# A change to a kernel

A Trainium2 kernel in raw Bass. Each change is traced through the code before it is run; then its result is given, and at the end why.

## The inputs

From the reference program:

~~~python
kernel_name = 'mk_gnn_resnorm_d2_gnn_r8_7e2000'
~~~

The reference program's inputs, by name, type and shape:

~~~text
x: float32 [12500, 256]
src: int32 [200000]
dst: int32 [200000]
edge_attr_4: float32 [200000, 4]
edge_attr_8: float32 [200000, 8]
L0_gnn_W: float32 [256, 256]
L0_gnn_att_src: float32 [4, 64]
L0_gnn_att_dst: float32 [4, 64]
L0_gnn_bias: float32 [256]
L0_gnn_skip_W: float32 [256, 256]
L1_gnn_w1_s: float32 [64, 64]
L1_gnn_w1_v: float32 [64, 64]
L1_gnn_wsc_s: float32 [64, 64]
L1_gnn_wsc_v: float32 [64, 64]
L1_gnn_w2_s: float32 [128, 64]
L1_gnn_w2_v: float32 [128, 64]
L1_gnn_fc_w1: float32 [8, 64]
L1_gnn_fc_w2: float32 [64, 64]
L1_gnn_fc_w3: float32 [64, 256]
L1_gnn_g_s: float32 [64]
L1_gnn_g_v: float32 [64]
~~~

## The kernel

This version passes the check below. Parts that the changes do not touch are left out, as marked.

~~~python
from contextlib import ExitStack
import numpy as np
import concourse.bass as bass
from concourse import mybir
F32 = mybir.dt.float32
BF16 = mybir.dt.bfloat16
I32 = mybir.dt.int32
U16 = mybir.dt.uint16
ALU = mybir.AluOpType
ACT = mybir.ActivationFunctionType
AX = mybir.AxisListType
RMAX = bass.bass_isa.ReduceOp.max
ds = bass.ds
P = 128
NO_NODE = 1 << 20
GROUP = 4
PAIR = 2
CHUNK = 7
TURN = 4
def sizes(n_nodes, n_edges):
    nb = -(-n_nodes // (P * 2 * CHUNK)) * 2 * CHUNK
    ew = -(-n_edges // P)
    t = -(-(ew + nb - 1) // P) * P
    return nb, nb * P, ew, t
def wait(eng, s, value):
    if not (isinstance(value, int) and value <= 0):
        eng.wait_ge(s, value)
def wait_apart(eng, s, value):
    if not (isinstance(value, int) and value <= 0):
        eng.wait_ge(s, value)
        eng.nop(nofuse=True)
def landed(g, slot, dmas=1):
    return dmas * (16 // TURN * g + 16 - 16 // TURN * slot)
def steps(eng, n, lead, tail, step):
    first, last = 2 * TURN, (n - lead) // TURN * TURN
    for g in range(-lead, first):
        step(g, g % TURN, lambda v: 0 <= v < n)
    with eng.Fori(first // TURN, last // TURN) as i:
        for slot in range(TURN):
            step(i * TURN + slot, slot, lambda v: True)
    for g in range(last, n + tail):
        step(g, g % TURN, lambda v: 0 <= v < n)
def kernel_body(nc, x, xT, edges_sd, window_ends, ea8, ea4, W, WT, att_src, att_dst, bias, skip_W,
                                w1_s, w1_v, wsc_s, wsc_v, w2_s, w2_v, fc_w1, fc_w2, fc_w3, g_s, g_v, out,
                                n_nodes, n_edges):
    NB, NP, EW, T = sizes(n_nodes, n_edges)
    D = x.shape[1]
    H, C = att_src.shape
    MUL = w1_s.shape[0]
    NBAS = fc_w1.shape[0]
    HW = D + H
    WR = D + 4
    OR = D + 1
    NG, NU, NC = T // GROUP, T // PAIR, T // P
    NQ = -(-NC // 4)
    SLOPE, EPS = 0.2, 1e-5
    S8, S64 = float(1 / np.sqrt(float(NBAS))), float(1 / np.sqrt(float(MUL)))
    INV_SQRT3 = 0.5773502691896258
    assert NP <= 1 << 16 and D == 256 and H * C == D and MUL == C == 64 and NBAS == 8 and NB <= P and D == 4 * MUL
    def dram(name, shape, dt):
        return nc.dram_tensor(name, shape, dt).ap()
# ... lines 62 to 66 left out
    ZERO = -(-(NP + P) // (NG * 32))
    part = [dram(f"part{k}", [NG * 32 * ZERO, OR], F32) for k in range(GROUP)]
    with ExitStack() as ctx:
        def sb(name, shape, dt=F32):
            return ctx.enter_context(nc.sbuf_tensor(name, shape, dt))
        def sem(name):
            return ctx.enter_context(nc.semaphore(name))
        def sems(prefix, names):
            return [sem(f"{prefix}_{n}") for n in names.split()]
        PS = ctx.enter_context(nc.psum_tensor("PS", [P, 8, 512], F32))
        ident = sb("ident", [P, P])
# ... lines 78 to 82 left out
        rank = rank_i[:, :].bitcast(F32)
        rank_b = sb("rank_b", [P, 1], BF16)
        rank_top = sb("rank_top", [P, 1])
        w2m = sb("w2m", [P, 3, MUL])
        gfull = sb("gfull", [P, D])
        srcF = sb("srcF", [P, T])
        valid = sb("valid", [P, T], BF16)
# ... lines 90 to 95 left out
        BIG = NB * 3 * D // 2
        big = sb("big", [P, BIG])
        ACC = BIG - NB * HW
        TABLES = 2 * EW + 2 * T + 4 * NC * P
# ... lines 100 to 103 left out
        ARENA = 10400
        arena = sb("arena", [P, ARENA])
        used = {}
        def cut_of(name, where, limit, n, at=None):
            at = used.get(name, 0) if at is None else at
            used[name] = at + n
            assert used[name] <= limit, (name, used[name], limit)
            return where[:, at:at + n]
        def cut(n, new_stage=False):
            return cut_of("arena", arena, ARENA, n, 0 if new_stage else None)
        def cut_b(n, new_stage=False):
            return cut_of("arena", arena, ARENA, n, B_KEPT if new_stage else None)
        def cut_a(n, new_stage=False):
            return cut_of("big", big, ACC, n, 0 if new_stage else None)
# ... lines 118 to 127 left out
        cnt = cut_a(8)
        two = cut_a(33)
# ... lines 130 to 138 left out
        B_KEPT = used["arena"]
        iota_n = cut(P)
        zeros = cut(ZERO * OR)[0:32, :]
        fc1 = cut(P)[0:2 * NBAS, :]
        fc2 = cut(P)
# ... lines 144 to 148 left out
        sh = cut(TURN * GROUP * 4).rearrange("p (s k d) -> p s k d", s=TURN, k=GROUP)
# ... lines 150 to 181 left out
        wt = cut(TURN * PAIR * WR, True).rearrange("p (s k d) -> p s k d", s=TURN, k=PAIR)
        c_ot = cut(2 * GROUP * P // 2).bitcast(BF16).rearrange("p (s k e) -> p s k e", s=2, k=GROUP)
        mid = cut(2 * PAIR * 6 * MUL).rearrange("p (s k c u) -> p s k c u", s=2, k=PAIR, c=6)
        midT = cut(PAIR * 3 * P).rearrange("p (k c e) -> p k c e", k=PAIR, c=3)
        oT_sb = cut(5 * P).rearrange("p (j e) -> p j e", j=5)
        o_sb = cut(PAIR * D).rearrange("p (k d) -> p k d", k=PAIR)
        same = cut(TURN * PAIR * P).rearrange("p (s k e) -> p s k e", s=TURN, k=PAIR)
        o_cmb = cut(TURN * PAIR * OR).rearrange("p (s k d) -> p s k d", s=TURN, k=PAIR)
        evs = cut(PAIR * 3 * MUL).rearrange("p (k d u) -> p k d u", k=PAIR, d=3)
        c_src = cut(GROUP * P // 2).bitcast(U16)
        turned = cut(PAIR * 3 * MUL).rearrange("p (k d u) -> p k d u", k=PAIR, d=3)
        evt = cut(PAIR * MUL).rearrange("p (k u) -> p k u", k=PAIR)
        c_d = sb("c_d", [P, TURN, PAIR])
        c_idx = sb("c_idx", [P, TURN, PAIR], I32)
        c_sh = sb("c_sh", [P, TURN, PAIR, 3])
        Y_BANK, T_BANK, O_BANK, OT_BANK, SUM_BANK = (0, 1), (2, 3), 4, (5, 6), 7
        oT = PS[:, 5:7, :].rearrange("p b n -> p (b n)")[:, P:6 * P].rearrange("p (j e) -> p j e", j=5)
        OT_S, OT_A, OT_D = 0, 1, (3, 2, 4)
        o_s = PS[:, T_BANK[1], 3 * P:4 * P]
        o_v = PS[:, O_BANK, :].rearrange("p (j k u) -> p k j u", j=4, k=PAIR)
        counts = PS[:, OT_BANK[1], 2 * P:2 * P + PAIR * 2].rearrange("p (k c) -> p k c", k=PAIR)
        c_num = sb("c_num", [P, TURN, PAIR, 2])
        d_p = cut(TURN * GROUP * OR, True).rearrange("p (s k d) -> p s k d", s=TURN, k=GROUP)
        d_x = cut(TURN * 2 * D).rearrange("p (s d) -> p s d", s=TURN)
# ... lines 206 to 210 left out
        (s_iota, s_zeroed, s_const, s_watt_in, s_w, s_scaled, s_ends, s_tab, s_tabp, s_win, s_watt, s_hwatt) = sems(
            "s", "iota zeroed const watt_in w scaled ends tab tabp win watt hwatt")
# ... lines 213 to 223 left out
         s_bout, s_br, s_bmid, s_blo) = sems(
            "b", "rden t sum skip v m e elu s mv rstd x1 xp xT y out r mid lo")
        s_bin, s_bst = sems("b_in", slots), sems("b_st", slots)
        (s_cy, s_csh, s_csame, s_cix, s_cpr, s_cmid, s_ccnt, s_cnum, s_cmt, s_cmT, s_coT, s_coTsb, s_co, s_cos, s_cov, s_cturn, s_csum, s_ccmb) = sems(
            "c", "y sh same ix pr mid cnt num mt mT oT oTsb o os ov turn sum cmb")
        s_cw, s_add = sems("c_w", slots), sems("c_add", slots)
        s_cin, s_cpa = sems("c_in", "0 1"), sems("c_pa", "0 1")
        (s_dsum, s_ddeg, s_ddn, s_do, s_dsq, s_dms, s_drs, s_dn, s_dz, s_dmv, s_drstd, s_dout) = sems(
# ... lines 232 to 234 left out
        TAB_WINDOWS, TAB_STEPS = 5, 8
        SD_PARTS = 2
        LG_PARTS, LG_SELF = 10, 13
        HUGE, RANGE = 1e30, 60.0
        IN_RANGE = "both rows are clamped to their range where they are built"
        N_W_ATT = 2 + 2 * H
        N_W = 2 + 8 + 3 + 2 * 6 + 4
        NCH = NB // CHUNK
        xv = xT.rearrange("(k p) n -> p k n", p=P)
        x1b = x1_tab.rearrange("(b p) d -> b p d", p=P)
        def one(v, i):
            return v[ds(i, 1)].rearrange("o p d -> (o p) d")
        def when_wide(eng):
            eng.wait_ge(s_flag, 1)
            return eng.If(eng.value_load(wide[:, :], min_val=0, max_val=1) > 0)
        def numbers(eng, row, at, n, below):
            return nc.values_load_multi_w_load_instructions(row[:, ds(at, n)], engines=(eng.engine,), min_val=0,
                                                            max_val=below - 1,
                                                            skip_runtime_bounds_check_because=IN_RANGE)[1]
        @block.sync
        def _(sp):
            loads = [0]
            def load(to, what, done=s_w):
                sp.dma_start(to, what).then_inc(done, 16)
                loads[0] += 1
            sp.dma_start(ends.bitcast(I32), window_ends.rearrange("(o s) w -> o s w", o=1).to_broadcast([NB, 2, EW])
# ... lines 261 to 268 left out
            def load_x(c, s, before):
                wait(sp, s_hps, before)
                sp.dma_start(x_in[:, s, :, :], xv[:, :, ds(c * (CHUNK * P), CHUNK * P)]).then_inc(s_xin[s], 16)
# ... lines 272 to 277 left out
                load(wm[MUL:P, 0, m, MUL:P], v_part)
                load(wm[0:MUL, 1, m, 0:MUL], v_part)
                load(wm[MUL:P, 1, m, MUL:P], v_part)
            load(w2m[:, 0, :], w2_s)
            load(w2m[:, 1, :], w2_v)
            load(w2m[0:MUL, 2, :], w2_v[MUL:2 * MUL, :])
            for i in range(2):
                load(fc1[i * NBAS:(i + 1) * NBAS, i * MUL:(i + 1) * MUL], fc_w1)
                load(fc2[i * MUL:(i + 1) * MUL, i * MUL:(i + 1) * MUL], fc_w2)
# ... lines 287 to 300 left out
            def step_a(g, s, there):
# ... lines 302 to 305 left out
                if there(g):
                    for k in range(GROUP):
                        sp.dma_start(part[k][ds(g * (32 * ZERO), 32 * ZERO), :].rearrange("(p r) d -> p (r d)", p=32),
                                     zeros[:, :]).then_inc(s_zero, 16)
                    wait(sp, s_wev, 6 * (g - 3))
                    sp.dma_start(sh[:, s, :, :], ea4[:, ds(g * GROUP, GROUP), :]).then_inc(s_sh[s], 16)
                n = (s + 1) % TURN
                if there(g + 1):
# ... lines 314 to 347 left out
            def step_c(u, s, there):
                if s % 2 == 0 and there(u + 4):
                    wait(sp, s_cy, u + 2)
                    sp.dma_start(c_ot[:, s // 2, :, :].rearrange("p k e -> p (k e)"), one(ot_tab, u // 2 + 2)
                                 ).then_inc(s_cin[s // 2], 16)
                n = (s + 3) % TURN
                if there(u + 3):
                    w = numbers(sp, window_row, (u + 3) * PAIR, PAIR, EW)
                    wait(sp, s_cmid, u)
                    wait(sp, s_csh, u)
                    for k in range(PAIR):
                        sp.dma_start(wt[:, n, k, :], one(wv, w[k])).then_inc(s_cw[n], 16)
                if s % 2 == 0 and there(u):
                    wait(sp, s_csame, u)
                    sp.dma_start(c_src[:, :],
                                 src_tab[ds(u * PAIR, GROUP), :].rearrange("(o k) e -> o (k e)", o=1
                                                                          ).to_broadcast([P, GROUP * P])
                                 ).then_inc(s_cpa[s // 2], 16)
# ... lines 366 to 369 left out
            def step_d(b, s, there):
                if there(b + 4):
                    wait(sp, s_dsum, b + 1)
                    for k in range(GROUP):
                        sp.dma_start(d_p[:, s, k, :], one(pb[k], b + 4)).then_inc(s_din[s], 16)
                n = (s + 2) % TURN
                if there(b + 2):
                    wait(sp, s_dz, b - 1)
                    sp.dma_start(d_x[:, n, :], one(x1b, b + 2)).then_inc(s_dx[n], 16)
# ... lines 379 to 400 left out
            def store_h(c, s):
                wait_apart(pool, s_hev, 2 * CHUNK * (c + 1))
                pool.dma_start(hv[ds(c, 1)].rearrange("o p k d -> (o p) k d"), h_out[:, s, :, :]
                               ).then_inc(s_hst[s], 16)
# ... lines 405 to 422 left out
            def step_a(g, s, there):
                if there(g):
                    wait_apart(pool, s_idx, g + 1)
                    for k in range(GROUP):
                        wait_apart(pool, s_agg, GROUP * (g - TURN) + k + 1)
                        pool.indirect_dma_start(hg[:, s, k, :], None, h_tab,
                                                bass.IndirectOffsetOnAxis(ap=sidx[:, s, k:k + 1], axis=0)
                                                ).then_inc(s_hg[s], 16)
# ... lines 431 to 450 left out
            def step_c(u, s, there):
                if there(u):
                    wait_apart(pool, s_cix, 2 * (u + 1))
                    for k in range(PAIR):
                        q = s % 2 * PAIR + k
                        wait_apart(pool, s_ccmb, u + 1)
                        wait_apart(pool, s_add[q], 8 * u - 8 * (s % 2))
                        pool.indirect_dma_start(part[q], bass.IndirectOffsetOnAxis(ap=c_idx[:, s, k:k + 1], axis=0),
                                                o_cmb[:, s, k, :], None, compute_op=ALU.add).then_inc(s_add[q], 16)
            steps(pool, NU, 0, 0, step_c)
            ob = out.rearrange("(b p) d -> b p d", p=P)
            def step_d(b, s, there):
                m, n, o = (s - 1) % TURN, (s + 2) % TURN, (s - 3) % TURN
                if there(b - 3):
                    wait_apart(pool, s_dout, 2 * (b - 2))
                    pool.dma_start(one(ob, b - 3), d_out[:, o, :]).then_inc(s_dst[o], 16)
                if there(b):
                    wait(pool, s_dms, b + 1)
                    g.tensor_tensor(d_n[:, s, 4:6], d_n[:, s, 2:4], half[:, 0:2], ALU.pow).then_inc(s_drs, 1)
                if there(b + 2):
                    wait(pool, s_ddeg, b + 3)
                    g.tensor_tensor(d_n[:, n, 1:2], d_n[:, n, 0:1], half[:, 0:1], ALU.pow).then_inc(s_ddn, 1)
                if there(b - 1):
                    wait(pool, s_dmv, 3 * b)
                    g.tensor_tensor(mv[:, m, 3:4], mv[:, m, 2:3], half[:, 0:1], ALU.pow).then_inc(s_drstd, 1)
            steps(pool, NB, 2, 3, step_d)
        @block.scalar
        def _(act):
# ... lines 479 to 481 left out
            def evacuate_h(c, s, stored):
                wait_apart(act, s_hst[s], stored)
                for k in range(CHUNK):
                    wait_apart(act, s_hps, CHUNK * c + k + 1)
                    a.copy(h_out[:, s, k, :], PS[:, k, 0:HW]).then_inc(s_hev, 1)
                    a.copy(logits[:, ds(c * CHUNK + k, 1), 0:2 * H].rearrange("p o j -> p (o j)"),
                           PS[:, k, D:D + 2 * H]).then_inc(s_hev, 1)
# ... lines 489 to 506 left out
            def sources(g, s):
                a.copy(sidx[:, s, :], srcF[:, ds(g * GROUP, GROUP)]).then_inc(s_idx, 1)
            def step_a(g, s, there):
                n, m, o = (s + 1) % TURN, (s - 1) % TURN, (s - 3) % TURN
                def radial_weights(i):
                    wait(act, s_f3, 2 * (g - 3) + i + 1)
                    for k in (2 * i, 2 * i + 1):
                        a.mul(wst[:, o, k, 0:2 * MUL], PS[:, 4 + i, k % 2 * D:k % 2 * D + 2 * MUL],
                              sh[:, o, k, 0:1]).then_inc(s_wev, 1)
                    a.copy(wst[:, o, 2 * i:2 * i + 2, 2 * MUL:D],
                           PS[:, 4 + i, :].rearrange("p (k d) -> p k d", k=2)[:, :, 2 * MUL:D]).then_inc(s_wev, 1)
# ... lines 518 to 537 left out
                if there(g + 1):
                    wait(act, s_otp, g + 2)
                    wait(act, s_otst[n], landed(g - 3, n) if there(g - 3) else 0)
                    wait(act, s_ad, g - 2)
                    a.copy(ots[:, n, :, :], otp).then_inc(s_ots, 1)
            steps(act, NG, 3, 3, step_a)
            def step_b(b, s, there):
# ... lines 545 to 552 left out
                if there(b - 2):
                    maps = PS[:, 3 + s % 2, :].rearrange("p (j m u) -> p j m u", j=2, m=2)
                    wait(act, s_by, b - 1)
                    a.copy(y3[:, ds(b - 2, 1), 0, :].rearrange("p o (j u) -> p (o j) u", j=2), maps[:, :, 0, :])
                    a.copy(b_x1[:, o, D:].rearrange("p (j u) -> p j u", j=2), maps[:, :, 1, :]).then_inc(s_bout, 1)
                if there(b - 1):
                    wait(act, s_bxp, b)
                    wait(act, s_by, b - 2)
                    a.copy(b_x1T[:, m % 2, :, :], PS[:, 2, 0:256].rearrange("p (k n) -> p k n", k=2)).then_inc(s_bxT, 1)
                if there(b - 2):
                    wait(act, s_br, b - 1)
                    a.copy(y3[:, ds(b - 2, 1), 1, :].rearrange("p o d -> p (o d)"), b_r[:, s % 2, :]).then_inc(s_bmid, 1)
            steps(act, NB, 1, 2, step_b)
            act.wait_ge(s_blo, NB)
            for s in range(TURN):
                act.wait_ge(s_bst[s], 16 * len(range(s, NB, TURN)))
            def step_c(u, s, there):
                o = (s - 3) % TURN
                def transposed(k):
                    wait(act, s_coT, u - 1)
                    wait(act, s_cmt, PAIR * (u - 1) + k + 1)
                    a.copy(midT[:, k, :, :], PS[:, T_BANK[k], 0:3 * P].rearrange("p (c e) -> p c e", c=3)
                           ).then_inc(s_cmT, 1)
                if there(u - 2):
                    wait(act, s_coT, u - 1)
                    wait(act, s_co, u - 2)
                    a.copy(oT_sb[:, :, :], oT).then_inc(s_coTsb, 1)
                if there(u - 1):
                    transposed(0)
                    transposed(1)
                if there(u - 3):
                    q = o % 2 * PAIR
                    wait(act, s_ccnt, u - 2)
                    wait(act, s_cix, 2 * (u - 6))
                    a.copy(c_num[:, o, :, :], counts).then_inc(s_cnum, 1)
                    wait_apart(act, s_cnum, u - 2)
                    for k in range(PAIR):
                        wait(act, s_add[q + k], 8 * (u - 3) - 8 * (o % 2) - 16 if there(u - 7) else 0)
                    a.copy(o_cmb[:, o, :, 0:D], PS[:, SUM_BANK, :].rearrange("p (k d) -> p k d", k=PAIR))
                    a.copy(o_cmb[:, o, :, D], c_num[:, o, :, 0]).then_inc(s_ccmb, 1)
                if there(u - 2):
                    wait(act, s_co, u - 1)
                    wait(act, s_csum, u - 2)
                    a.copy(o_sb[:, :, 0:MUL], o_s.rearrange("p (k u) -> p k u", k=PAIR)).then_inc(s_cos, 1)
                if there(u):
                    wait(act, s_cw[s], landed(u, s, PAIR))
                    wait(act, s_cov, u - 3)
                    a.copy(c_sh[:, s, :, :], wt[:, s, :, D + 1:D + 4]).then_inc(s_csh, 1)
            steps(act, NU, 0, 3, step_c)
            def step_d(b, s, there):
                n = (s + 1) % TURN
                if there(b + 1):
                    wait(act, s_do, b + 2)
                    wait(act, s_dms, b - 2)
                    a.activation(d_q[:, n, 0:MUL], d_o[:, n, 0:MUL], ACT.Square, scale=float(1 / np.sqrt(MUL)),
                                 accum_out=d_n[:, n, 6:7])
                    a.activation(d_q[:, n, MUL:D], d_o[:, n, MUL:D], ACT.Square, scale=float(1 / np.sqrt(3 * MUL)),
                                 accum_out=d_n[:, n, 7:8]).then_inc(s_dsq, 1)
            steps(act, NB, 1, 0, step_d)
        @block.tensor
        def _(pe):
            mm = nc.tensor.matmul
            pe.wait_ge(s_const, 1)
            pe.wait_ge(s_tab, TAB_WINDOWS)
            mm(PS[0:NB, 7, 64:65], upper[0:NB, 0:NB], cnt[0:NB, 3:4], start=True, stop=True).then_inc(s_tabp, 1)
            pe.wait_ge(s_tab, TAB_STEPS)
            for c in range(NC):
# ... lines 620 to 633 left out
            def node_maps(c, s, arrived):
                pe.wait_ge(s_xin[s], arrived)
                for k in range(CHUNK):
                    wait(pe, s_hev, 2 * (CHUNK * (c - 1) + k + 1))
                    for j in range(2):
                        last = mm(PS[:, k, 0:D + 2 * H], x_in[:, s, j, k * P:(k + 1) * P], Wx[:, j, :],
                                  start=(j == 0), stop=(j == 1))
                    last.then_inc(s_hps, 1)
# ... lines 642 to 672 left out
                def third_layer():
                    wait(pe, s_h2, g - 2)
                    wait(pe, s_wev, 6 * (g - 3))
                    for k in range(2):
                        for i in range(2):
                            last = mm(PS[:, 4 + i, k * D:(k + 1) * D],
                                      h2[i * MUL:(i + 1) * MUL, o % 2, k * P:(k + 1) * P],
                                      fc3[i * MUL:(i + 1) * MUL, :], start=True, stop=True)
                            if k == 1:
                                last.then_inc(s_f3, 1)
                def sums(k):
                    t = GROUP * (g - 2) + k
                    wait(pe, s_msg, t + 1)
                    wait(pe, s_acc, t - 1)
                    mm(PS[:, 2 + k % 2, 0:HW], oh[:, p, k, :], hg[:, p, k, :], start=True, stop=True).then_inc(s_agg, 1)
# ... lines 688 to 721 left out
            def step_b(b, s, there):
# ... lines 723 to 731 left out
                if there(b + 2):
                    wait(pe, s_bin[n], landed(b + 2, n, 3))
                    wait(pe, s_bv, b + 1)
                    mm(PS[:, n % 2, 0:D], b_xT[:, n, 0, :], skw[:, 0, :], start=True, stop=False)
                    mm(PS[:, n % 2, 0:D], b_xT[:, n, 1, :], skw[:, 1, :], start=False, stop=False)
                    mm(PS[:, n % 2, 0:D], ones[0:1, :], brow[:, :], start=False, stop=True).then_inc(s_bskip, 1)
                if there(b - 1):
                    wait(pe, s_bx1, 2 * b)
# ... lines 740 to 745 left out
            def step_c(u, s, there):
                n, m, o = (s + 1) % TURN, (s - 1) % TURN, (s - 3) % TURN
                def transpose_mid(k):
                    wait(pe, s_cmid, u)
                    wait(pe, s_cmT, PAIR * (u - 2) + k + 1)
                    if k == 1:
                        wait(pe, s_cos, u - 2)
                    for j in range(3):
                        last = nc.tensor.transpose(PS[:, T_BANK[k], j * P:(j + 1) * P],
                                                   mid[:, m % 2, k, 2 * j:2 * j + 2, :].rearrange("p c u -> p (c u)"),
                                                   ident[:, :])
                    last.then_inc(s_cmt, 1)
                def sum_equal():
                    wait(pe, s_cos, u - 2)
                    wait(pe, s_cov, u - 2)
                    wait(pe, s_csame, u - 2)
                    wait(pe, s_ccmb, u - 3)
                    for k in range(PAIR):
                        last = mm(PS[:, SUM_BANK, k * D:(k + 1) * D], same[:, o, k, :], o_sb[:, k, :], start=True,
                                  stop=True)
                    last.then_inc(s_csum, 1)
                def count():
                    wait(pe, s_cnum, u - 3)
                    for k in range(PAIR):
                        eq = same[:, o, k, :].bitcast(BF16)[:, 1::2]
                        mm(counts[:, k, 0:1], eq, valid[:, ds((u - 3) * PAIR + k, 1)], start=True, stop=True)
                        last = mm(counts[:, k, 1:2], eq, rank_b[:, :], start=True, stop=True)
                    last.then_inc(s_ccnt, 1)
                if there(u - 2):
                    wait(pe, s_coTsb, u - 2)
                    wait(pe, s_cnum, u - 3)
                    for row, which, chunk, n_chunks, to in ((0, 0, 0, 1, OT_S), (0, 1, 1, 1, OT_A), (MUL, 1, 1, 2, OT_D[0]),
                                                            (0, 2, 2, 1, OT_D[1])):
                        rows_used = slice(row, P if which == 0 else row + MUL)
                        for k in range(PAIR):
                            if which == 0:
                                wait(pe, s_cmT, PAIR * (u - 1))
                            last = mm(oT[k * MUL:(k + 1) * MUL, to:to + n_chunks, :].rearrange("p j e -> p (j e)"),
                                      w2m[rows_used, which, :],
                                      midT[rows_used, k, chunk:chunk + n_chunks, :].rearrange("p c e -> p (c e)"),
                                      start=True, stop=True, tile_position=(row, k * MUL))
                    last.then_inc(s_coT, 1)
                if there(u + 1):
                    b = numbers(pe, block_row, (u + 1) * PAIR, PAIR, NB)
                if there(u - 1):
                    transpose_mid(0)
                    transpose_mid(1)
                if there(u + 1):
                    if n % 2 == 0:
                        wait(pe, s_cin[n // 2], landed(u + 1, n))
                    wait(pe, s_cmid, u)
                    for k in range(PAIR):
                        for i in (2, 1, 0):
                            last = mm(PS[:, Y_BANK[n % 2], k * D:(k + 1) * D], c_ot[:, n // 2, n % 2 * PAIR + k, :],
                                      y3[:, ds(b[k], 1), i, :].rearrange("p o d -> p (o d)"),
                                      start=(i == 2), stop=(i == 0))
                    last.then_inc(s_cy, 1)
                if there(u - 3):
                    sum_equal()
                    wait(pe, s_coTsb, u - 1 if there(u - 2) else u - 2)
                    count()
                if there(u - 2):
                    wait(pe, s_coTsb, u - 1)
                    wait(pe, s_cmT, PAIR * u if there(u - 1) else PAIR * (u - 1))
                    nc.tensor.transpose(o_s, oT_sb[:, OT_S, :], ident[:, :])
                    wait(pe, s_cov, u - 2)
                    for j, of in enumerate((OT_A,) + OT_D):
                        last = nc.tensor.transpose(PS[:, O_BANK, j * P:(j + 1) * P], oT_sb[:, of, :], ident[:, :])
                    last.then_inc(s_co, 1)
            steps(pe, NU, 1, 3, step_c)
            pe.wait_ge(s_ccmb, NU)
            def step_d(b, s, there):
                n = (s + 3) % TURN
                if there(b + 3):
                    wait(pe, s_din[n], landed(b + 3, n, GROUP))
                    wait(pe, s_do, b)
                    for k in range(GROUP):
                        last = mm(PS[:, n, 0:OR], ident[:, :], d_p[:, n, k, :], start=(k == 0), stop=(k == GROUP - 1))
                    last.then_inc(s_dsum, 1)
            steps(pe, NB, 3, 0, step_d)
        @block.vector
        def _(dve):
            v = nc.vector
            v.memset(att[:, :, :], 0.0)
            v.memset(wm[:, :, :, :], 0.0)
            for tile in (zeros, fc2, two):
                v.memset(tile[:, :], 0.0)
            v.memset(ones[:, :], 1.0)
            v.memset(fc1[:, :], 0.0).then_inc(s_zeroed, 1)
# ... lines 835 to 838 left out
            v.tensor_scalar(rank_top[:, :], rank, 2.5, None, ALU.mult)
            v.tensor_scalar(upper[:, :], iota_n[:, :], part_no[:, 0:1], None, ALU.is_gt).then_inc(s_const, 1)
            tab = [0]
            def link(ins):
                tab[0] += 1
                ins.then_inc(s_tab, 1)
                dve.wait_ge(s_tab, tab[0])
# ... lines 846 to 864 left out
            link(v.tensor_tensor(tile_col[:, :], cols[:, :, 1], tile_col[:, :], ALU.add))
            v.tensor_scalar(wcol[:, :], tile_col[:, :], float(EW - 1), None, ALU.min).then_inc(s_win, 1)
            dve.wait_ge(s_win, 1)
            v.memset(tables[:, 0:2 * EW + 2 * T], 0.0).then_inc(s_acc0, 1)
            dve.wait_ge(s_w, 16 * N_W)
            v.tensor_scalar(wm[:, :, :, :], wm[:, :, :, :], S64, None, ALU.mult)
            v.tensor_scalar(fc3[:, :], fc3[:, :], S64 / 2, None, ALU.mult)
            v.tensor_scalar(fc2[:, :], fc2[:, :], S64 / 2, None, ALU.mult)
            v.tensor_scalar(fc1[:, :], fc1[:, :], S8, None, ALU.mult)
            v.tensor_scalar(w2m[MUL:P, 0, :], w2m[MUL:P, 0, :], INV_SQRT3, None, ALU.mult).then_inc(s_scaled, 1)
            dve.wait_ge(s_sdin, 16 * NC)
            v.tensor_copy(sd_f[:, :, 0, :], sd_in[:, :, 0, :])
            v.tensor_tensor(sd_f[:, :, 1, :], sd_in[:, :, 1, :],
# ... lines 878 to 885 left out
            def link_lg(ins):
                lg[0] += 1
                ins.then_inc(s_lg, 1)
                dve.wait_ge(s_lg, lg[0])
            def leaky(to, z):
                return v.scalar_tensor_tensor(to, z, SLOPE, z, ALU.mult, ALU.max)
            a_src = logits[:, :, 0:H]
# ... lines 893 to 899 left out
            link_lg(v.tensor_reduce(spread[:, 0:1], m_red[0:1, :], AX.X, ALU.max))
            v.tensor_scalar(wide[:, :], spread[:, 0:1], RANGE, None, ALU.is_gt).then_inc(s_flag, 1)
            for q in range(NQ):
                n = min(4, NC - 4 * q) * P
# ... lines 904 to 944 left out
                def half_silu(to, t, z):
                    return v.scalar_tensor_tensor(to, t, 1.0, z, ALU.add, ALU.mult)
                def message(k):
                    x = hg[:, o, k, 0:D].rearrange("p (h c) -> p h c", h=H)
                    v.tensor_tensor(x, x, hg[:, o, k, D:HW].rearrange("p (h o) -> p h o", o=1).to_broadcast([P, H, C]),
                                    ALU.mult).then_inc(s_msg, 1)
                def add_up(k):
                    t = GROUP * (g - 2) + k
                    wait(dve, s_agg, t + 1)
                    wait(dve, s_acc, t)
                    x = acc[:, ds(b[k], 1), :].rearrange("p o d -> p (o d)")
                    v.tensor_tensor(x, x, PS[:, 2 + k % 2, 0:HW], ALU.add).then_inc(s_acc, 1)
# ... lines 957 to 1011 left out
            def mean_and_variance(s, b, done):
                wait_apart(dve, done, 3 * b + 1)
                v.bn_aggr(mv[:, s, 0:2], stat[:, s, :]).then_inc(done, 1)
            def variance_plus_eps(s, b, done):
                wait(dve, done, 3 * b + 2)
                v.tensor_scalar(mv[:, s, 2:3], mv[:, s, 1:2], EPS, None, ALU.add).then_inc(done, 1)
            def normalized(to, of, s):
                return v.tensor_scalar(to, of, mv[:, s, 0:1], mv[:, s, 3:4], ALU.subtract, ALU.mult)
# ... lines 1020 to 1063 left out
            def step_c(u, s, there):
                m = s
                if there(u):
                    y = PS[:, Y_BANK[s % 2], :].rearrange("p (k d u) -> p k d u", k=PAIR, d=4)
                    w = wt[:, s, :, 0:D].rearrange("p k (a b u) -> p k a b u", a=2, b=2)
                    sh1 = wt[:, s, :, D + 1:D + 4].rearrange("p k (d o) -> p k d o", o=1).to_broadcast([P, PAIR, 3, MUL])
                    wait(dve, s_cy, u + 1)
                    wait(dve, s_cw[s], landed(u, s, PAIR))
                    wait(dve, s_cmt, PAIR * (u - 1))
                    def spread(z):
                        return z.rearrange("p k (o u) -> p k o u", o=1).to_broadcast([P, PAIR, 3, MUL])
                    v.tensor_tensor(evs[:, :, :, :], y[:, :, 1:4, :], sh1, ALU.mult).then_inc(s_cpr, 1)
                    v.tensor_tensor(mid[:, s % 2, :, 0:3:2, :], w[:, :, :, 0, :],
                                    y[:, :, 0:1, :].to_broadcast([P, PAIR, 2, MUL]), ALU.mult).then_inc(s_cpr, 1)
                    v.tensor_tensor(mid[:, s % 2, :, 3:6, :], y[:, :, 1:4, :], spread(w[:, :, 0, 1, :]), ALU.mult)
                if there(u - 4):
                    wait(dve, s_cnum, u - 3)
                    v.tensor_scalar(c_d[:, m, :], c_num[:, m, :, 1], rank_top[:, 0:1], trash[:, 0:1], ALU.is_ge, ALU.mult
                                    ).then_inc(s_cix, 1)
                if there(u):
                    wait(dve, s_cpr, 4 * u + 1)
                    v.tensor_tensor(evt[:, :, :], evs[:, :, 0, :], evs[:, :, 1, :], ALU.add).then_inc(s_cpr, 1)
                if there(u - 3):
                    wait(dve, s_co, u - 2)
                    wait(dve, s_csh, u - 2)
                    wait(dve, s_csum, u - 3)
                    v.tensor_tensor(turned[:, :, :, :], o_v[:, :, 0:1, :].to_broadcast([P, PAIR, 3, MUL]),
                                    c_sh[:, (s - 3) % TURN, :, :].rearrange("p k (d o) -> p k d o", o=1
                                                                            ).to_broadcast([P, PAIR, 3, MUL]),
                                    ALU.mult).then_inc(s_cturn, 1)
                if there(u):
                    wait(dve, s_cpr, 4 * u + 3)
                    v.tensor_tensor(evt[:, :, :], evt[:, :, :], evs[:, :, 2, :], ALU.add).then_inc(s_cpr, 1)
                if there(u - 3):
                    wait(dve, s_cturn, u - 2)
                    v.tensor_tensor(o_sb[:, :, MUL:D].rearrange("p k (d u) -> p k d u", d=3), turned[:, :, :, :],
                                    o_v[:, :, 1:4, :], ALU.add).then_inc(s_cov, 1)
                if there(u - 4):
                    wait(dve, s_cix, 2 * u - 7)
                    for k in range(PAIR):
                        wait(dve, s_add[m % 2 * PAIR + k], 8 * (u - 8) + 16 - 8 * (m % 2) if there(u - 8) else 0)
                    v.tensor_tensor(c_idx[:, m, :], c_d[:, m, :], srcF[:, ds((u - 4) * PAIR, PAIR)], ALU.max
                                    ).then_inc(s_cix, 1)
                if there(u):
                    wait(dve, s_cpr, 4 * u + 4)
                    v.tensor_tensor(mid[:, s % 2, :, 1, :], evt[:, :, :], w[:, :, 1, 1, :], ALU.mult
                                    ).then_inc(s_cmid, 1)
                p = (s - 2) % TURN
                if p % 2 == 0 and there(u - 2):
                    wait(dve, s_cpa[p // 2], landed(u - 2, p))
                    wait(dve, s_csum, u - 4)
                    wait(dve, s_ccnt, u - 4)
                    v.tensor_tensor(same[:, p:p + 2, :, :].rearrange("p s k e -> p (s k) e"),
                                    c_src.rearrange("p (k e) -> p k e", k=GROUP),
                                    srcF[:, ds((u - 2) * PAIR, GROUP)].rearrange("p (k o) -> p k o", o=1
                                                                                         ).to_broadcast([P, GROUP, P]),
                                    ALU.is_equal).then_inc(s_csame, 2)
            steps(dve, NU, 0, 4, step_c)
            def step_d(b, s, there):
                n2, n, m = (s + 2) % TURN, (s + 1) % TURN, (s - 1) % TURN
                if there(b - 1):
                    wait(dve, s_drs, b)
                    v.scalar_tensor_tensor(d_z[:, m, 0:MUL], d_o[:, m, 0:MUL], d_n[:, m, 4:5], gfull[:, 0:MUL],
                                           ALU.mult, ALU.mult).then_inc(s_dn, 1)
                    v.scalar_tensor_tensor(d_z[:, m, MUL:D], d_o[:, m, MUL:D], d_n[:, m, 5:6], gfull[:, MUL:D],
                                           ALU.mult, ALU.mult).then_inc(s_dn, 1)
                if there(b + 1):
                    wait(dve, s_ddn, b + 2)
                    wait(dve, s_dx[n], landed(b + 1, n))
                    v.scalar_tensor_tensor(d_o[:, n, :], PS[:, n, 0:D], d_n[:, n, 1:2], d_x[:, n, D:], ALU.mult,
                                           ALU.add).then_inc(s_do, 1)
                if there(b):
                    wait(dve, s_dsq, b + 1)
                    v.tensor_scalar(d_n[:, s, 2:4], d_n[:, s, 6:8], EPS, None, ALU.add).then_inc(s_dms, 1)
                if there(b - 1):
                    wait(dve, s_dn, 2 * b)
                    v.tensor_tensor(d_z[:, m, :], d_z[:, m, :], d_x[:, m, 0:D], ALU.add).then_inc(s_dz, 1)
                if there(b + 2):
                    wait(dve, s_dsum, b + 3)
                    v.tensor_scalar(d_n[:, n2, 0:1], PS[:, n2, D:D + 1], 1.0, float(2 * MUL), ALU.max, ALU.mult
                                    ).then_inc(s_ddeg, 1)
                if there(b - 2):
                    wait(dve, s_drstd, b - 1)
                    wait(dve, s_dst[n2], landed(b - 6, n2) if there(b - 6) else 0)
                    normalized(d_out[:, n2, 0:MUL], d_z[:, n2, 0:MUL], n2).then_inc(s_dout, 1)
                if there(b - 1):
                    wait(dve, s_dz, b)
                    v.bn_stats(stat[:, m, :], d_z[:, m, :]).then_inc(s_dmv, 1)
                if there(b - 2):
                    normalized(d_out[:, n2, MUL:D].rearrange("p (u d) -> p d u", d=3),
                               d_z[:, n2, MUL:D].rearrange("p (d u) -> p d u", d=3), n2).then_inc(s_dout, 1)
                if there(b - 1):
                    mean_and_variance(m, b - 1, s_dmv)
                if there(b - 1):
                    variance_plus_eps(m, b - 1, s_dmv)
            steps(dve, NB, 2, 2, step_d)
_WEIGHTS = ["bias", "skip_W", "w1_s", "w1_v", "wsc_s", "wsc_v", "w2_s", "w2_v", "fc_w1", "fc_w2", "fc_w3", "g_s", "g_v"]
def kernel(**inputs):
# ... lines 1162 to 1192 left out
    aps = {k: nc.dram_tensor(f"in_{k}", v.shape, mybir.dt.from_np(v.dtype), kind="ExternalInput").ap()
           for k, v in arrays.items()}
    out = nc.dram_tensor("out", [np_, x.shape[1]], F32, kind="ExternalOutput").ap()
# ... lines 1196 to 1199 left out
~~~

## The check

Each version is built for the chip and then run in the instruction-level simulator with its race detector on. The run must end, and the outputs must be finite and agree with the reference within bounds. A version can fail by a data race, a semaphore race, a deadlock, NaN or inf, wrong values, a read of memory that it has not written, or a refusal by the build. The simulator fills memory that was never written with NaN and refuses most reads of bytes that still belong to an earlier tile.

## Change 1, to the kernel above

~~~diff
--- before.py
+++ after.py
@@ -83,7 +83,7 @@
         rank = rank_i[:, :].bitcast(F32)
         rank_b = sb("rank_b", [P, 1], BF16)
         rank_top = sb("rank_top", [P, 1])
-        w2m = sb("w2m", [P, 3, MUL])
+        w2m = sb("w2m", [P, 5 * MUL])
         gfull = sb("gfull", [P, D])
         srcF = sb("srcF", [P, T])
         valid = sb("valid", [P, T], BF16)
@@ -183,8 +183,7 @@
         c_ot = cut(2 * GROUP * P // 2).bitcast(BF16).rearrange("p (s k e) -> p s k e", s=2, k=GROUP)
         mid = cut(2 * PAIR * 6 * MUL).rearrange("p (s k c u) -> p s k c u", s=2, k=PAIR, c=6)
         midT = cut(PAIR * 3 * P).rearrange("p (k c e) -> p k c e", k=PAIR, c=3)
-        oT_sb = cut(5 * P).rearrange("p (j e) -> p j e", j=5)
-        o_sb = cut(PAIR * D).rearrange("p (k d) -> p k d", k=PAIR)
+        o_sb = cut(2 * PAIR * D).rearrange("p (s k d) -> p s k d", s=2, k=PAIR)
         same = cut(TURN * PAIR * P).rearrange("p (s k e) -> p s k e", s=TURN, k=PAIR)
         o_cmb = cut(TURN * PAIR * OR).rearrange("p (s k d) -> p s k d", s=TURN, k=PAIR)
         evs = cut(PAIR * 3 * MUL).rearrange("p (k d u) -> p k d u", k=PAIR, d=3)
@@ -194,12 +193,11 @@
         c_d = sb("c_d", [P, TURN, PAIR])
         c_idx = sb("c_idx", [P, TURN, PAIR], I32)
         c_sh = sb("c_sh", [P, TURN, PAIR, 3])
-        Y_BANK, T_BANK, O_BANK, OT_BANK, SUM_BANK = (0, 1), (2, 3), 4, (5, 6), 7
-        oT = PS[:, 5:7, :].rearrange("p b n -> p (b n)")[:, P:6 * P].rearrange("p (j e) -> p j e", j=5)
-        OT_S, OT_A, OT_D = 0, 1, (3, 2, 4)
-        o_s = PS[:, T_BANK[1], 3 * P:4 * P]
-        o_v = PS[:, O_BANK, :].rearrange("p (j k u) -> p k j u", j=4, k=PAIR)
-        counts = PS[:, OT_BANK[1], 2 * P:2 * P + PAIR * 2].rearrange("p (k c) -> p k c", k=PAIR)
+        Y_BANK, T_BANK, O_BANK, SUM_BANK = (0, 1), (2, 3), (4, 5), (6, 7)
+        mapped = PS[:, O_BANK[0]:O_BANK[0] + PAIR, 0:5 * MUL].rearrange("p k (j u) -> p k j u", j=5)
+        o_s, o_a, o_d = mapped[:, :, 0, :], mapped[:, :, 1:2, :], mapped[:, :, 2:5, :]
+        summed = PS[:, SUM_BANK[0]:SUM_BANK[0] + PAIR, 0:D]
+        counts = PS[:, SUM_BANK[0]:SUM_BANK[0] + PAIR, D:D + 2]
         c_num = sb("c_num", [P, TURN, PAIR, 2])
         d_p = cut(TURN * GROUP * OR, True).rearrange("p (s k d) -> p s k d", s=TURN, k=GROUP)
         d_x = cut(TURN * 2 * D).rearrange("p (s d) -> p s d", s=TURN)
@@ -224,8 +222,8 @@
          s_bout, s_br, s_bmid, s_blo) = sems(
             "b", "rden t sum skip v m e elu s mv rstd x1 xp xT y out r mid lo")
         s_bin, s_bst = sems("b_in", slots), sems("b_st", slots)
-        (s_cy, s_csh, s_csame, s_cix, s_cpr, s_cmid, s_ccnt, s_cnum, s_cmt, s_cmT, s_coT, s_coTsb, s_co, s_cos, s_cov, s_cturn, s_csum, s_ccmb) = sems(
-            "c", "y sh same ix pr mid cnt num mt mT oT oTsb o os ov turn sum cmb")
+        (s_cy, s_csh, s_csame, s_cix, s_cpr, s_cmid, s_ccnt, s_cnum, s_cmt, s_cmT, s_co, s_cos, s_cov, s_cturn, s_csum, s_ccmb) = sems(
+            "c", "y sh same ix pr mid cnt num mt mT o os ov turn sum cmb")
         s_cw, s_add = sems("c_w", slots), sems("c_add", slots)
         s_cin, s_cpa = sems("c_in", "0 1"), sems("c_pa", "0 1")
         (s_dsum, s_ddeg, s_ddn, s_do, s_dsq, s_dms, s_drs, s_dn, s_dz, s_dmv, s_drstd, s_dout) = sems(
@@ -238,7 +236,7 @@
         HUGE, RANGE = 1e30, 60.0
         IN_RANGE = "both rows are clamped to their range where they are built"
         N_W_ATT = 2 + 2 * H
-        N_W = 2 + 8 + 3 + 2 * 6 + 4
+        N_W = 2 + 8 + 5 + 2 * 6 + 4
         NCH = NB // CHUNK
         xv = xT.rearrange("(k p) n -> p k n", p=P)
         x1b = x1_tab.rearrange("(b p) d -> b p d", p=P)
@@ -278,9 +276,10 @@
                 load(wm[MUL:P, 0, m, MUL:P], v_part)
                 load(wm[0:MUL, 1, m, 0:MUL], v_part)
                 load(wm[MUL:P, 1, m, MUL:P], v_part)
-            load(w2m[:, 0, :], w2_s)
-            load(w2m[:, 1, :], w2_v)
-            load(w2m[0:MUL, 2, :], w2_v[MUL:2 * MUL, :])
+            load(w2m[:, 0:MUL], w2_s)
+            load(w2m[0:MUL, MUL:2 * MUL], w2_v[0:MUL, :])
+            for half_no, to in ((1, 2), (0, 3), (1, 4)):
+                load(w2m[half_no * MUL:(half_no + 1) * MUL, to * MUL:(to + 1) * MUL], w2_v[MUL:2 * MUL, :])
             for i in range(2):
                 load(fc1[i * NBAS:(i + 1) * NBAS, i * MUL:(i + 1) * MUL], fc_w1)
                 load(fc2[i * MUL:(i + 1) * MUL, i * MUL:(i + 1) * MUL], fc_w2)
@@ -569,17 +568,22 @@
             def step_c(u, s, there):
                 o = (s - 3) % TURN
                 def transposed(k):
-                    wait(act, s_coT, u - 1)
+                    wait(act, s_co, u - 1)
                     wait(act, s_cmt, PAIR * (u - 1) + k + 1)
                     a.copy(midT[:, k, :, :], PS[:, T_BANK[k], 0:3 * P].rearrange("p (c e) -> p c e", c=3)
                            ).then_inc(s_cmT, 1)
                 if there(u - 2):
-                    wait(act, s_coT, u - 1)
-                    wait(act, s_co, u - 2)
-                    a.copy(oT_sb[:, :, :], oT).then_inc(s_coTsb, 1)
+                    q = s % 2
+                    wait(act, s_co, u - 1)
+                    wait(act, s_csum, u - 3)
+                    a.copy(o_sb[:, q, :, 0:MUL], o_s).then_inc(s_cos, 1)
                 if there(u - 1):
                     transposed(0)
                     transposed(1)
+                if there(u):
+                    wait(act, s_cw[s], landed(u, s, PAIR))
+                    wait(act, s_cov, u - 3)
+                    a.copy(c_sh[:, s, :, :], wt[:, s, :, D + 1:D + 4]).then_inc(s_csh, 1)
                 if there(u - 3):
                     q = o % 2 * PAIR
                     wait(act, s_ccnt, u - 2)
@@ -588,16 +592,8 @@
                     wait_apart(act, s_cnum, u - 2)
                     for k in range(PAIR):
                         wait(act, s_add[q + k], 8 * (u - 3) - 8 * (o % 2) - 16 if there(u - 7) else 0)
-                    a.copy(o_cmb[:, o, :, 0:D], PS[:, SUM_BANK, :].rearrange("p (k d) -> p k d", k=PAIR))
+                    a.copy(o_cmb[:, o, :, 0:D], summed)
                     a.copy(o_cmb[:, o, :, D], c_num[:, o, :, 0]).then_inc(s_ccmb, 1)
-                if there(u - 2):
-                    wait(act, s_co, u - 1)
-                    wait(act, s_csum, u - 2)
-                    a.copy(o_sb[:, :, 0:MUL], o_s.rearrange("p (k u) -> p k u", k=PAIR)).then_inc(s_cos, 1)
-                if there(u):
-                    wait(act, s_cw[s], landed(u, s, PAIR))
-                    wait(act, s_cov, u - 3)
-                    a.copy(c_sh[:, s, :, :], wt[:, s, :, D + 1:D + 4]).then_inc(s_csh, 1)
             steps(act, NU, 0, 3, step_c)
             def step_d(b, s, there):
                 n = (s + 1) % TURN
@@ -748,8 +744,6 @@
                 def transpose_mid(k):
                     wait(pe, s_cmid, u)
                     wait(pe, s_cmT, PAIR * (u - 2) + k + 1)
-                    if k == 1:
-                        wait(pe, s_cos, u - 2)
                     for j in range(3):
                         last = nc.tensor.transpose(PS[:, T_BANK[k], j * P:(j + 1) * P],
                                                    mid[:, m % 2, k, 2 * j:2 * j + 2, :].rearrange("p c u -> p (c u)"),
@@ -761,8 +755,7 @@
                     wait(pe, s_csame, u - 2)
                     wait(pe, s_ccmb, u - 3)
                     for k in range(PAIR):
-                        last = mm(PS[:, SUM_BANK, k * D:(k + 1) * D], same[:, o, k, :], o_sb[:, k, :], start=True,
-                                  stop=True)
+                        last = mm(summed[:, k, :], same[:, o, k, :], o_sb[:, o % 2, k, :], start=True, stop=True)
                     last.then_inc(s_csum, 1)
                 def count():
                     wait(pe, s_cnum, u - 3)
@@ -771,20 +764,14 @@
                         mm(counts[:, k, 0:1], eq, valid[:, ds((u - 3) * PAIR + k, 1)], start=True, stop=True)
                         last = mm(counts[:, k, 1:2], eq, rank_b[:, :], start=True, stop=True)
                     last.then_inc(s_ccnt, 1)
-                if there(u - 2):
-                    wait(pe, s_coTsb, u - 2)
-                    wait(pe, s_cnum, u - 3)
-                    for row, which, chunk, n_chunks, to in ((0, 0, 0, 1, OT_S), (0, 1, 1, 1, OT_A), (MUL, 1, 1, 2, OT_D[0]),
-                                                            (0, 2, 2, 1, OT_D[1])):
-                        rows_used = slice(row, P if which == 0 else row + MUL)
-                        for k in range(PAIR):
-                            if which == 0:
-                                wait(pe, s_cmT, PAIR * (u - 1))
-                            last = mm(oT[k * MUL:(k + 1) * MUL, to:to + n_chunks, :].rearrange("p j e -> p (j e)"),
-                                      w2m[rows_used, which, :],
-                                      midT[rows_used, k, chunk:chunk + n_chunks, :].rearrange("p c e -> p (c e)"),
-                                      start=True, stop=True, tile_position=(row, k * MUL))
-                    last.then_inc(s_coT, 1)
+                def second_map():
+                    wait(pe, s_cos, u - 2)
+                    wait(pe, s_cov, u - 2)
+                    for k in range(PAIR):
+                        wait(pe, s_cmT, PAIR * (u - 1) + k + 1)
+                        for j, to in enumerate((slice(0, MUL), slice(MUL, 3 * MUL), slice(3 * MUL, 5 * MUL))):
+                            last = mm(PS[:, O_BANK[k], to], midT[:, k, j, :], w2m[:, to], start=True, stop=True)
+                    last.then_inc(s_co, 1)
                 if there(u + 1):
                     b = numbers(pe, block_row, (u + 1) * PAIR, PAIR, NB)
                 if there(u - 1):
@@ -802,16 +789,9 @@
                     last.then_inc(s_cy, 1)
                 if there(u - 3):
                     sum_equal()
-                    wait(pe, s_coTsb, u - 1 if there(u - 2) else u - 2)
                     count()
-                if there(u - 2):
-                    wait(pe, s_coTsb, u - 1)
-                    wait(pe, s_cmT, PAIR * u if there(u - 1) else PAIR * (u - 1))
-                    nc.tensor.transpose(o_s, oT_sb[:, OT_S, :], ident[:, :])
-                    wait(pe, s_cov, u - 2)
-                    for j, of in enumerate((OT_A,) + OT_D):
-                        last = nc.tensor.transpose(PS[:, O_BANK, j * P:(j + 1) * P], oT_sb[:, of, :], ident[:, :])
-                    last.then_inc(s_co, 1)
+                if there(u - 1):
+                    second_map()
             steps(pe, NU, 1, 3, step_c)
             pe.wait_ge(s_ccmb, NU)
             def step_d(b, s, there):
@@ -828,7 +808,7 @@
             v = nc.vector
             v.memset(att[:, :, :], 0.0)
             v.memset(wm[:, :, :, :], 0.0)
-            for tile in (zeros, fc2, two):
+            for tile in (zeros, fc2, two, w2m):
                 v.memset(tile[:, :], 0.0)
             v.memset(ones[:, :], 1.0)
             v.memset(fc1[:, :], 0.0).then_inc(s_zeroed, 1)
@@ -871,7 +851,7 @@
             v.tensor_scalar(fc3[:, :], fc3[:, :], S64 / 2, None, ALU.mult)
             v.tensor_scalar(fc2[:, :], fc2[:, :], S64 / 2, None, ALU.mult)
             v.tensor_scalar(fc1[:, :], fc1[:, :], S8, None, ALU.mult)
-            v.tensor_scalar(w2m[MUL:P, 0, :], w2m[MUL:P, 0, :], INV_SQRT3, None, ALU.mult).then_inc(s_scaled, 1)
+            v.tensor_scalar(w2m[MUL:P, 0:MUL], w2m[MUL:P, 0:MUL], INV_SQRT3, None, ALU.mult).then_inc(s_scaled, 1)
             dve.wait_ge(s_sdin, 16 * NC)
             v.tensor_copy(sd_f[:, :, 0, :], sd_in[:, :, 0, :])
             v.tensor_tensor(sd_f[:, :, 1, :], sd_in[:, :, 1, :],
@@ -1083,21 +1063,21 @@
                 if there(u):
                     wait(dve, s_cpr, 4 * u + 1)
                     v.tensor_tensor(evt[:, :, :], evs[:, :, 0, :], evs[:, :, 1, :], ALU.add).then_inc(s_cpr, 1)
-                if there(u - 3):
-                    wait(dve, s_co, u - 2)
-                    wait(dve, s_csh, u - 2)
+                if there(u - 2):
+                    wait(dve, s_co, u - 1)
+                    wait(dve, s_csh, u - 1)
                     wait(dve, s_csum, u - 3)
-                    v.tensor_tensor(turned[:, :, :, :], o_v[:, :, 0:1, :].to_broadcast([P, PAIR, 3, MUL]),
-                                    c_sh[:, (s - 3) % TURN, :, :].rearrange("p k (d o) -> p k d o", o=1
+                    v.tensor_tensor(turned[:, :, :, :], o_a.to_broadcast([P, PAIR, 3, MUL]),
+                                    c_sh[:, (s - 2) % TURN, :, :].rearrange("p k (d o) -> p k d o", o=1
                                                                             ).to_broadcast([P, PAIR, 3, MUL]),
                                     ALU.mult).then_inc(s_cturn, 1)
                 if there(u):
                     wait(dve, s_cpr, 4 * u + 3)
                     v.tensor_tensor(evt[:, :, :], evt[:, :, :], evs[:, :, 2, :], ALU.add).then_inc(s_cpr, 1)
-                if there(u - 3):
-                    wait(dve, s_cturn, u - 2)
-                    v.tensor_tensor(o_sb[:, :, MUL:D].rearrange("p k (d u) -> p k d u", d=3), turned[:, :, :, :],
-                                    o_v[:, :, 1:4, :], ALU.add).then_inc(s_cov, 1)
+                if there(u - 2):
+                    wait(dve, s_cturn, u - 1)
+                    v.tensor_tensor(o_sb[:, s % 2, :, MUL:D].rearrange("p k (d u) -> p k d u", d=3), turned[:, :, :, :],
+                                    o_d, ALU.add).then_inc(s_cov, 1)
                 if there(u - 4):
                     wait(dve, s_cix, 2 * u - 7)
                     for k in range(PAIR):
~~~

### Trace

1. The hunks in order.
   - `w2m` goes from [P,3,64] to [P,320].
   - `oT_sb` goes; `o_sb` gets two slots.
   - Banks: Y 0,1; T 2,3; O 4,5; SUM 6,7. `mapped`, `summed` and `counts` are new views.
   - `s_coT` and `s_coTsb` go. `N_W` counts 5 `w2m` loads.
   - Act: `o_s` copy first, `c_sh` copy before the `c_num` block, `transposed` waits `s_co`.
   - PE: `transpose_mid` loses a wait; `second_map` replaces two blocks and runs at u-1.
   - Vector: `w2m` memset and scale; `turned` and `o_sb` at u-2.

2. Weights. Loads: `w2_s`, `w2_v[0:MUL]`, and three in the loop, so 5, matching `N_W`. Columns 64:128 hold v0 on rows 0:64, 128:192 v1 on rows 64:128, 192:256 v1 on rows 0:64, 256:320 v1 on rows 64:128. The untouched halves need zeros: the memset of `w2m[:, :]` supplies them, and precedes the `s_zeroed` increment. Do the loads follow the memset? Whether SP waits `s_zeroed` before these loads is in a left-out part; `fc1`, `fc2` and `wm` have the same need and are loaded around them (`wm` before, `fc` after), and `wm` is also memset before that increment. The increment sits on the last memset, on the in-order Vector queue, but completion of earlier memsets is covered in the same way for `fc2`.

3. Algebra. `mid` chunks: 0:3:2 are 0 and 2, 1 is the dot product, 3:6 the vectors. midT chunk j holds pair (2j, 2j+1). Chunk 0 with `w2_s` gives o_s (K=128). Chunk 1 is (mid 2, mid 3): columns 64:128 from rows 0:64 with v0 give A; columns 128:192 from rows 64:128 with v1 give D0. Chunk 2 is (mid 4, mid 5): D1 and D2. The old order was OT_A from v0 chunk 1 row 0, OT_D[0] rows MUL chunks 1 and 2 (d 0 and d 2), OT_D[1] row 0 chunk 2 (d 1). The new order j=2,3,4 is d 0,1,2: equal. The output of `mm(out, midT, w2m)` is lhsT.T @ rhs: edges on partitions, 64 or 128 columns. No transpose is needed.

4. Shapes. `o_s` is [P,2,64]; copied to `o_sb[:, q, :, 0:MUL]`, [P,2,64]. `o_a` is [P,2,1,64], broadcast to 3. `o_d` is [P,2,3,64]. `summed` [P,2,256]; `counts` [P,2,2] at columns 256:258. Each matmul stays in one bank: 320 and 258 fp32 are under 512. All groups in `mapped`, `summed` and `counts` are start=True, stop=True, single, so clearing bits loses nothing. In `turned`, one PSUM tensor input and one SBUF; the add likewise. Space: `oT_sb` frees 640 floats, `o_sb` adds 512, so what this stage cuts from the arena shrinks; `w2m` grows by 128 floats, 512 bytes per partition.

5. `second_map` at step u handles item u-1: waits `s_cmT >= 2(u-1)+k+1`, i.e. 2u for k=1. At u=1: needs 1 then 2. Act at u=1 runs `transposed` for item 0, raising it to 2 after `s_cmt >= 1, 2`, raised by `transpose_mid` earlier in PE step 1. It closes. `s_cos >= u-2` and `s_cov >= u-2` mean items through u-3 are read; the previous item is u-2. Is bank 4 being overwritten while item u-2 is read? At PE step u, item u-2 was mapped at PE step u-1, making `s_co` u-1. Its act read is at act step u and raises `s_cos` to u-1. The wait at PE step u asks only `s_cos >= u-2`. Other waits must therefore be examined.

6. The Act side: `s_cmT >= 2(u-1)+1` is raised by act step u's `transposed(0)`, which is issued after the `o_s` copy of item u-2 in act step u. Act's queue is strict FIFO, but issue order is not claimed to be completion order. Does `sum_equal` at PE step u help? It waits `s_cos, u-2`, `s_cov, u-2`, item u-3. So the `o_s` read is covered only by ACT's in-order execution plus `s_cmT`; the skill's PSUM page states ScalarE/VectorE queues are strict FIFO, which is about order.

7. The Vector side: `turned` and the `o_d` add read `mapped` for item u-2 in Vector step u, after `s_co >= u-1`, and raise `s_cov` to u-1. PE step u's `second_map` writes banks 4,5 for item u-1 after `s_cov >= u-2`. Does anything else hold PE? Its chain at step u: `transpose_mid` waits `s_cmid >= u` (Vector step u-1's end). The Y matmul for u+1 waits `s_cmid, u`. `sum_equal` waits `s_cov, u-2`, `s_csame, u-2`, `s_ccmb, u-3`. `s_cmT` is reached by Act after `s_co >= u-1`, `s_csum >= u-3` and `s_cmt`. None needs Vector step u.8. Run by hand at u=10. PE step 9 mapped item 8 and raised `s_co` to 9. Vector step 10 first waits `s_cy >= 11`, which PE step 10's Y matmul raises. PE then goes on: `sum_equal` (`s_cos`, `s_cov`, `s_csame` all at 8, `s_ccmb >= 7`), `count` (`s_cnum >= 7`), `second_map`: `s_cos >= 8`, `s_cov >= 8`, `s_cmT >= 19`. Meanwhile Vector step 10 still has `evs`, two `mid` products, a third, the `c_d` op and `evt` before `turned` reads item 8. Act step 10 gives `s_cmT` 19 after `s_co >= 9`, `s_csum >= 7` and `s_cmt >= 19`, all free of Vector step 10. So PE may write bank 4 with item 9 while or before Vector reads item 8 there.
   - Could `s_cov >= 8` mean item 8 is read? Item 0 raises it to 1 (u=2), so 8 covers items 0 to 7. It does not.
   - First trip: u=2 writes item 1 with `s_cov >= 0`, which `wait` drops, while Vector step 2 reads item 0.
   - Last trip: u=NU writes item NU-1 with `s_cov >= NU-2`, while item NU-2 is read under `s_cov` rising to NU-1.

9. Is another slot in play? `mapped` picks banks 4 and 5 by k, not by u, so consecutive items share the very same bytes. The Trainium skill's page on PSUM says an engine pair on one bank and quadrant at once raises an error and must be semaphore-guarded, so this is also a bank conflict.

10. Remaining places.
    - midT: Act overwrites item u-2 after `s_co >= u-1`, its map complete; closed.
    - `o_sb`: item u-2 goes to slot s%2 after `s_csum >= u-3` (items to u-4); `sum_equal` reads item u-3 in `o % 2`, the other slot, and (s-3)%2 equals (u-3)%2. Vector waits the same `s_csum`; closed.
    - SUM banks: `s_ccmb >= u-3` follows the reads of item u-4's sums and, by `s_cnum`, its counts. Act reads sums after `s_ccnt`, raised by a later PE matmul; the TensorE page states matmuls complete in program order.
    - T_BANK: the dropped `s_cos` wait guarded `o_s` in bank 3, which no longer holds it.
    - `c_sh`: slot s last held item u-4; `s_cov >= u-3` covers its reader. `turned` for item u-2 waits `s_csh >= u-1`; closed.
    - Deadlock: at u, Act needs `s_co >= u-1` from PE step u-1, and PE needs Act's `s_cmT` after `s_cmt` of the same step; no cycle shows.

11. Weighing. The algebra, weights and space close. The fault is `second_map` waiting `s_cov, u-2` before overwriting banks whose Vector readers for item u-2 only bring `s_cov` to u-1. It is unordered on every trip from u=2. On the timing of step 8 wrong values would follow, but the race detector should meet the unordered pair first. The forecast is a data race on PSUM banks 4 and 5 between TensorE's map of item u-1 and VectorE's reads of item u-2.

Verdict before the run: it fails with a data race (chance of passing: 4 in 100).

### Result

The version failed with a data race.

~~~text
PsumBankConflict: PSUM bank conflict (core 0): DVE READ(PS) and the earlier Activation READ(PS) both use PSUM bank 4, partitions 0-31, and nothing orders them: the earlier instruction is Activation instruction #5787 and engine DVE is only synchronized with Activation instructions through #5785.
Prior Instruction I-3394 : ACT TensorCopy wait:S[c_o]>=1 out=[dt.float32@arena_set+4896:[[10400, 128], [256, 2], [1, 64]]] in=[dt.float32@PS_set+2048:[[4096, 128], [512, 2], [1, 64]]]  update:S[c_os]++1
Current Instruction I-9312 : DVE TensorTensor wait:S[c_sh]>=1 out=[dt.float32@arena_set+9640:[[10400, 128], [1, 384]]] in=[dt.float32@PS_set+2112:[[4096, 128], [512, 2], [0, 3], [1, 64]], dt.float32@c_sh_set:[[24, 128], [1, 6], [0, 64]]] op=AluOpType.mult  update:S[c_turn]++1
~~~

## Trying a fix

The message names two reads of PSUM bank 4: Activation instruction #5787 copies `o_s` with `S[c_o]>=1` and raises `c_os`; VectorE multiplies `o_a` into `turned` and raises `c_turn`. Both belong to item 0 at u=2. Both wait only for `second_map`, whose own `s_cmT` wait orders Activation only as far as the `midT` copies, consistent with #5785. The new `mapped` view puts `o_s` beside `o_a` and `o_d` in banks 4 and 5; before, `o_s` lay in bank 3. VectorE therefore has to wait for `s_cos` of the same item. Separately, as trace steps 7 and 8 found, `second_map` overwrites item u-2 on `s_cos` and `s_cov` at u-2, although its reads raise both to u-1. Both slips need mending: one wait alone leaves the other open.

~~~diff
--- before.py
+++ after.py
@@ -766,6 +766,6 @@
                     last.then_inc(s_ccnt, 1)
                 def second_map():
-                    wait(pe, s_cos, u - 2)
-                    wait(pe, s_cov, u - 2)
+                    wait(pe, s_cos, u - 1)
+                    wait(pe, s_cov, u - 1)
                     for k in range(PAIR):
                         wait(pe, s_cmT, PAIR * (u - 1) + k + 1)
@@ -1066,4 +1066,5 @@
                 if there(u - 2):
                     wait(dve, s_co, u - 1)
+                    wait(dve, s_cos, u - 1)
                     wait(dve, s_csh, u - 1)
                     wait(dve, s_csum, u - 3)
~~~

Each item now passes through banks 4 and 5 in one chain: map, `o_s` copy, `turned` and the `o_d` add, next map. No cycle shows: Activation's copy at step u needs only earlier PE steps, and VectorE's step u needs PE's Y matmul, issued before `second_map`. At u=1 the waits vanish; at u=NU both counts reach NU-1. What remains is a fault in a left-out part, such as the order of the `w2m` loads, or another hidden bank conflict. Chance of passing: 87 in 100.

The patched version passed the check.

The run confirms the three changed waits together on the simulator, not on a chip; none was tested alone. They cure both gaps and give up overlap of the `o_s` and `o_a` reads. The raised `s_cos` wait in `second_map` adds nothing beside `s_cov`, which now follows it. "Both wait only for `second_map`": VectorE also waits for `s_csh`. "VectorE therefore has to wait": separate banks would do too.

## Why change 1 failed

By the Trainium skill's PSUM page, two engines need an order between their accesses to one bank and quadrant, reads included. Before the change separate banks, 3 and 4, kept these reads apart. A bank's next write also needs an order after the reads of the item being replaced. A chip is harmed when the reads overlap: that page measured `PSUM_COLLISION` for ScalarE and VectorE reads, with mostly wrong data.

The trace in hindsight. The verdict, a data race, was right, but the reported pair was two reads, where the trace forecast TensorE's write against Vector's read. Steps 5 to 7 placed both reads after `s_co` but never paired them. Step 8's race stands in the code and went unreported; the patched version, which passed, waits `u - 1` there.

False: step 8, "which PE step 10's Y matmul raises"; PE step 9 handles item 10 and raises `s_cy` to 11, step 10 to 12. Step 8, "two `mid` products, a third"; there are two. Step 2's load order rested on left-out lines.

To carry over. When a change packs results read by ScalarE and VectorE into one PSUM bank and quadrant, pair the two reads as well as each read with TensorE's write, since both may start on the same semaphore.
